# A change to a kernel

A Trainium2 kernel in raw Bass. Each change is traced through the code before it is run; then its result is given, and at the end why.

## The inputs

The reference program's inputs, by name, type and shape:

~~~text
x: float32 [3125, 48]
src: int32 [100000]
dst: int32 [100000]
edge_attr_40: float32 [100000, 40]
edge_type_8: int32 [100000]
edge_weight: float32 [100000]
edge_weight1: float32 [100000, 1]
node_type_119: int32 [3125]
node_vec: float32 [3125]
L0_gnn_Wq: float32 [4, 48, 48]
L0_gnn_gq: float32 [4, 48]
L0_gnn_bq: float32 [4, 48]
L0_gnn_Wk: float32 [4, 48, 48]
L0_gnn_gk: float32 [4, 48]
L0_gnn_bk: float32 [4, 48]
L0_gnn_Wm: float32 [4, 48, 48]
L0_gnn_Wu: float32 [4, 96, 48]
L0_gnn_go: float32 [4, 48]
L0_gnn_bo: float32 [4, 48]
L0_gnn_F1W: float32 [40, 48]
L0_gnn_F1b: float32 [48]
L0_gnn_F2W: float32 [48, 48]
L0_gnn_F2b: float32 [48]
L0_gnn_gn: float32 [48]
L0_gnn_bn: float32 [48]
L0_gnn_emb: float32 [119, 32]
L0_gnn_adapt: float32 [32, 32]
L3_gnn_weight1: float32 [8, 48, 48]
L3_gnn_weight2: float32 [8, 48, 48]
L3_gnn_bias1: float32 [48]
L3_gnn_bias2: float32 [48]
~~~

## The kernel

This version passes the check below. Parts that the changes do not touch are left out, as marked.

~~~python
import math
from contextlib import ExitStack
import numpy as np
import concourse.bass as bass
import concourse.mybir as mybir
F32 = mybir.dt.float32
BF16 = mybir.dt.bfloat16
F16 = mybir.dt.float16
I32 = mybir.dt.int32
ALU = mybir.AluOpType
ACT = mybir.ActivationFunctionType
X = mybir.AxisListType.X
P = 128
N = 3125
E = 100000
H = 48
RBF = 40
# ... lines 18 to 20 left out
NB = -(-N // P)
TAIL = N - (NB - 1) * P
EP = 125
ET = E // EP
PAIRS = NB * NB
G = 4
T = -(-(E // P + PAIRS + (G - 1) * NB) // (4 * G)) * (4 * G)
NG = T // G
PAD = 48
CW, W, NORM, SL, DL, GIDX = 50, 51, 52, 53, 54, 55
GATES = 56
RW = GATES + H
META = GATES - CW
# ... lines 34 to 40 stand in the diff
FIRST = 2048
SW = H + 1
SPB = 10
CHUNK = 50
ROW = 2 * P * NB
HOT = 3
CAP = 60.0
class Chain:
    def __init__(self, engine, sem, base=0):
        self.engine, self.sem, self.base, self.n = engine, sem, base, 0
    def note(self, instruction):
        self.n += 1
        instruction.then_inc(self.sem, 1)
    def step(self, instruction):
        self.note(instruction)
        self.engine.wait_ge(self.sem, self.base + self.n)
def sort_edges(nc, mem, io):
    KT = 20
    RT = 8
# ... lines 60 to 62 left out
    RSLOTS = 4
    STEPS = 18
    READ = RT + 1
    FR = 12
    with ExitStack() as ctx:
        def sb(name, shape, dt):
            return ctx.enter_context(nc.sbuf_tensor(name, shape, dt))
        def ps(name, shape, dt=F32):
            return ctx.enter_context(nc.psum_tensor(name, shape, dt))
        def sem(name):
            return ctx.enter_context(nc.semaphore(name))
        sblk = sb("sblk", [EP, ET], F32)
        dblk = sb("dblk", [EP, ET], F32)
# ... lines 76 to 82 left out
        def sb(name, shape, dt):
            return inner.enter_context(nc.sbuf_tensor(name, shape, dt))
# ... lines 85 to 91 left out
        turn = sb("turn", [EP, ET], F32)
# ... lines 93 to 99 left out
        tiles = sb("tiles", [NB, NB], F32)
        ends = sb("ends", [NB, NB], F32)
        rows = sb("rows", [NB, 1], F32)
        before = sb("before", [NB, 1], F32)
        base = sb("base", [NB, NB], F32)
# ... lines 105 to 109 left out
        counts = sb("counts", [NB, NB], F32)
# ... lines 111 to 132 left out
        def inner_ps(name, shape, dt=F32):
            return inner.enter_context(nc.psum_tensor(name, shape, dt))
# ... lines 135 to 138 left out
        with nc.Block() as block:
            @block.sync
            def _(sp):
# ... lines 142 to 146 left out
                whole = mem["REC"].rearrange("(p k r) w -> p k r w", p=P, r=FR)
                for k in range(T // FR):
                    sp.dma_start(whole[:, k], fill[:]).then_inc(s_filled, 16)
# ... lines 150 to 153 left out
                sp.wait_ge(s_filled, 16 * (T // FR) + 128)
            @block.gpsimd
            def _(pool):
# ... lines 157 to 160 left out
                nc.gpsimd.iota(iota25[:], [[1, NB]], base=0, channel_multiplier=0,
                               allow_small_or_imprecise_dtypes=True).then_inc(s_const, 1)
# ... lines 163 to 316 left out
                    ch.step(v.tensor_copy(mem["pair"][:, a:a + w], pair_ps[:, c, 0:w]))
                    ch.step(v.tensor_copy(mem["sblk_t"][:, a:a + w], sb_ps[:, c, 0:w]))
        inner.close()
        def sb(name, shape, dt):
            return ctx.enter_context(nc.sbuf_tensor(name, shape, dt))
        rec = sb("rec", [EP, RSLOTS, RT, RW], F32)
# ... lines 323 to 327 left out
        places = sb("places", [NB, 2, RT, 2, NB], F32)
        part = sb("part", [EP, RT, 2, NB], F32)
# ... lines 330 to 336 left out
        place = sb("place", [EP, RSLOTS, RT], I32)
# ... lines 338 to 342 left out
        s_zero = sem("s_zero")
        s_ea = [sem(f"s_ea{b}") for b in range(RSLOTS)]
        s_scat = [sem(f"s_scat{b}") for b in range(RSLOTS)]
        s_hot = sem("s_hot")
        s_meta = sem("s_meta")
        s_turned = sem("s_turned")
# ... lines 349 to 361 left out
        turned = [ps(f"turned{b}", [NB, RT, P], BF16) for b in range(2)]
# ... lines 363 to 367 left out
        with nc.Block() as block:
# ... lines 369 to 423 left out
            def _(pe):
                def lists(n, slot, first):
                    b = slot % 2
                    pe.wait_ge(s_hot, n * 2 + 2)
# ... lines 428 to 435 left out
                    last.then_inc(s_turned, 1)
                def filters(n, slot, first):
                    pe.wait_ge(s_eat[slot], loaded(n, slot, 16, RSLOTS))
                    pe.sem_inc(s_tick, 1)
# ... lines 440 to 443 left out
                def starts(n, slot, first):
                    pe.wait_ge(s_evac, n + 1)
                    pe.sem_inc(s_tick, 1)
# ... lines 447 to 463 left out
            def _(dve):
# ... lines 465 to 468 left out
                dve.wait_ge(s_zero, 1)
                def hots(n, slot, first):
                    b = slot % 2
                    cols = bass.ds(n * RT, RT)
                    iota = iota25[:].unsqueeze(1).to_broadcast([EP, RT, NB])
                    v.tensor_tensor(ohc[:, b], dblk[:, cols].unsqueeze(2).to_broadcast([EP, RT, NB]), iota,
                                    ALU.is_equal)
                    v.tensor_copy(keyp[:, b], key[:, cols]).then_inc(s_hot, 1)
                    v.tensor_tensor(ohb[:, b], sblk[:, cols].unsqueeze(2).to_broadcast([EP, RT, NB]), iota,
                                    ALU.is_equal).then_inc(s_hot, 1)
                def ranks(n, slot, first):
# ... lines 480 to 482 left out
                    if not first:
                        dve.wait_ge(s_scat[slot], loaded(n, slot, 16 * RT, RSLOTS) - 16 * RT)
                    v.tensor_copy(rec[:, slot, :, CW:GATES], meta[:, cols]).then_inc(s_meta, 1)
# ... lines 486 to 503 left out
                    dve.sem_inc(s_place, 1)
                    assert ch.n == STEPS, ch.n
                def weigh(n, slot, first):
                    dve.wait_ge(s_gate, n + 1)
                    v.tensor_tensor(rec[:, slot, :, GATES:RW], gate[:],
                                    meta[:, bass.ds(n * RT, RT), 0:1].to_broadcast([EP, RT, H]), ALU.mult
                                    ).then_inc(s_gated, 1)
                in_turns(dve, [(hots, 0), (ranks, 1), (weigh, 1)], RSLOTS, RSTEPS)
                ch = Chain(dve, s_dve2, RSTEPS * STEPS)
                place2 = mem["place2"][:]
                lane, tile = pos2[:].bitcast(I32), keyf[:].bitcast(I32)
                ch.step(v.tensor_copy(place2, pos2[:]))
                ch.note(v.tensor_scalar(lane, place2, P - 1, 2, ALU.bitwise_and, ALU.logical_shift_left))
                ch.step(v.tensor_scalar(tile, place2, 7, G - 1, ALU.logical_shift_right, ALU.bitwise_and))
# ... lines 518 to 520 left out
def constants(nc, mem):
    with nc.sbuf_tensor("diff", [P, P], F32) as diff, nc.semaphore("s_diff") as s_diff, \
            nc.semaphore("s_made") as s_made, nc.Block() as block:
        @block.gpsimd
        def _(pool):
            nc.gpsimd.iota(diff[:], [[1, P]], base=0, channel_multiplier=-1,
                           allow_small_or_imprecise_dtypes=True).then_inc(s_diff, 1)
            for name in ("iota", "iota_bf"):
                nc.gpsimd.iota(mem[name][:], [[1, P]], base=0, channel_multiplier=0,
                               allow_small_or_imprecise_dtypes=True).then_inc(s_diff, 1)
        @block.vector
        def _(dve):
            dve.wait_ge(s_diff, 3)
            for name in ("ident_bf", "ident_hf", "ident"):
                nc.vector.tensor_scalar(mem[name][:], diff[:], 0.0, None, ALU.is_equal).then_inc(s_made, 1)
            nc.vector.tensor_scalar(mem["upper"][:], diff[:], 0.0, None, ALU.is_gt).then_inc(s_made, 1)
            nc.vector.tensor_scalar(mem["lower"][:], diff[:], 0.0, None, ALU.is_lt).then_inc(s_made, 1)
            nc.vector.tensor_scalar(mem["apart"][:], diff[:], 0.0, -BIG, ALU.not_equal, ALU.mult).then_inc(s_made, 1)
# ... lines 539 to 571 stand in the diff
                ch = Chain(dve, s_tab)
# ... lines 573 to 579 stand in the diff
                ch.note(v.tensor_scalar(mem["fresh"][:], mem["goes_on"][:], 0.0, -2 * BIG, ALU.is_equal, ALU.mult))
                ch.step(v.tensor_tensor(upto[:], sblk_g[0:1].unsqueeze(1).to_broadcast([1, NB, NG]),
# ... lines 582 to 597 stand in the diff
                                               by_group(sblk)[:, :, 0], ALU.mult, ALU.add))
                blk2 = mem["blk2"][:]
                ch.step(v.tensor_scalar(blk2, blk2, float(NB - 1), None, ALU.min))
                ch.note(v.tensor_scalar(sums_at[:], blk2, float(SPB), float(512 - SPB * SW), ALU.is_ge, ALU.mult))
                ch.step(v.tensor_scalar(bank[:], blk2, float(2 * SPB), float(512 - SPB * SW), ALU.is_ge, ALU.mult))
                ch.step(v.tensor_tensor(sums_at[:], sums_at[:], bank[:], ALU.add))
# ... lines 604 to 610 stand in the diff
        hd = room.sb("hd", [P, SLOTS, G, P], BF16)
# ... lines 612 to 654 stand in the diff
                        act.wait_ge(s_sums, n - 1)
                    nc.scalar.copy(hs_wide[:, b % 2], turned[:, b, :, 2]).then_inc(s_wide, 1)
                def weighted(n, b, first):
                    act.wait_ge(s_hot, n + 1)
                    for j in range(G):
# ... lines 660 to 676 stand in the diff
                    pe.wait_ge(s_hot, n + 1)
                    if past(n, 2):
                        pe.wait_ge(s_turned, n - 1)
                    for j in range(G):
                        nc.tensor.transpose(ptr[b % 2][:, j, 0], hd[:, b, j], mem["ident_bf"][:])
                        last = nc.tensor.transpose(ptr[b % 2][:, j, 1], turned[:, b, j, 2], mem["ident_bf"][:])
                    last.then_inc(s_ptr, 1)
# ... lines 684 to 706 stand in the diff
                                               ALU.is_equal)
                    last.then_inc(s_hs, 1)
                def destinations(n, b, first):
# ... lines 710 to 731 stand in the diff
    mem = {}
    mem["REC"] = dram("REC", [T * P, RW])
    mem["REC_G"] = mem["REC"].rearrange("(g p r) w -> g p (r w)", p=P, r=G)
    mem["REC2"] = dram("REC2", [T2 * P, META - 2])
    mem["REC2_G"] = mem["REC2"].rearrange("(g p r) w -> g p (r w)", p=P, r=G)
    mem["META"] = dram("META", [EP, ET, META])
# ... lines 738 to 744 stand in the diff
        mem[name] = nc.alloc_sbuf_tensor("m_" + name, shape, dt)
    return mem
def early(nc, ctx, mem, tiles):
    for name, shape, dt in tiles:
        mem[name] = ctx.enter_context(nc.sbuf_tensor("m_" + name, shape, dt, side="right"))
def numbers(mem, n, a, b):
    return mem["REC_G"][bass.ds(n, 1)].rearrange("g p (j w) -> p (g j) w", w=RW)[:, :, a:b]
class Room:
    def __init__(self, nc, ctx, prefix):
        self.nc, self.ctx, self.prefix, self.sems = nc, ctx, prefix, []
        ctx.callback(self.clear)
    def sb(self, name, shape, dt=F32):
        return self.ctx.enter_context(self.nc.sbuf_tensor(self.prefix + name, shape, dt))
    def ps(self, name, shape, dt=F32):
        return self.ctx.enter_context(self.nc.psum_tensor(self.prefix + name, shape, dt))
    def sem(self, name):
        self.sems.append(self.nc.alloc_semaphore(self.prefix + name))
        return self.sems[-1]
# ... lines 763 to 765 left out
def in_turns(engine, stages, slots=2, count=NG):
    most = max(lag for _, lag in stages)
    def turn(n, slot):
        for stage, lag in stages:
            if isinstance(n, int):
                if 0 <= n - lag < count:
                    stage(n - lag, (n - lag) % slots, n - lag < slots)
            else:
                stage(n - lag, (slot - lag) % slots, False)
# ... lines 775 to 782 left out
def laps(engine, stages, slots=12, count=NG):
    most = max(lag for _, lag in stages)
    assert most < slots and count % slots == 0
    def turn(n, slot, lap):
        for stage, lag in stages:
            if isinstance(n, int):
                if 0 <= n - lag < count:
                    stage(n - lag, (n - lag) % slots, (n - lag) // slots)
            else:
                stage(n - lag, (slot - lag) % slots, lap if slot >= lag else lap - 1)
# ... lines 793 to 800 left out
def loaded(n, slot, each, slots):
    return each * (n // slots) + each if isinstance(n, int) else (each // slots) * (n - slot) + each
def past(n, count):
    return not isinstance(n, int) or n >= count
# ... lines 805 to 820 left out
def norm(nc, dve, ch, sc, out, x, g=None, b=None):
# ... lines 822 to 854 left out
def turn_nodes(nc, pe, x, w, banks, s_turned, s_copied, ident):
    for q in range(-(-NB // 4)):
# ... lines 857 to 860 left out
        last.then_inc(s_turned, 1)
# ... lines 862 to 868 left out
    for name, shape, dt in (("h", [P, NB, H], F32), ("x", [P, NB, H], F32), ("mult", [P, NB], F32),
                            ("logm", [P, NB], F32), ("sums", [P, NB, SW], F32),
                            ("rows", [P, 2 + 2 * LAYERS, H], F32),
                            ("nothing", [1, P], F32), ("zeros", [1, SPB * SW], F32)):
        mem[name] = nc.alloc_sbuf_tensor("m_" + name, shape, dt)
# ... lines 874 to 879 left out
        room = Room(nc, ctx, "i_")
# ... lines 881 to 887 left out
        s_zero, s_z, s_x, s_w, s_ei = (room.sem(n) for n in ("s_zero", "s_z", "s_x", "s_w", "s_ei"))
        s_turned, s_copied, s_ej, s_dve, s_clip, s_log = (
            room.sem(n) for n in ("s_turned", "s_copied", "s_ej", "s_dve", "s_clip", "s_log"))
# ... lines 891 to 929 left out
            def _(act):
                act.wait_ge(s_clip, 1)
                nc.scalar.activation(mem["logm"][:], clipped[:], ACT.Ln).then_inc(s_log, 1)
                copy_turned(nc, act, eiT, GD, banks, s_turned, s_copied)
# ... lines 934 to 950 left out
                v.tensor_scalar(clipped[:], mem["mult"][:], 1.0, None, ALU.max).then_inc(s_clip, 1)
                dve.wait_ge(s_x, 32)
                ch.note(v.tensor_tensor(gd[:, :, 0:H], mem["x"][:], per_node(mem["mult"][:], H), ALU.mult))
                ch.note(v.tensor_copy(gd[:, :, 80], mem["mult"][:]))
# ... lines 955 to 963 left out
    _, values = nc.values_load_multi_w_load_instructions(
        mem["where"][0:1, bass.ds(n * WHERE, WHERE)], engines=[nc.tensor.engine], min_val=0,
        max_val=(NB - 1) * (DW * FIRST + SW3),
        skip_runtime_bounds_check_because="tile_tables works them out from blocks below NB")
    return values
def first_places(pe, mem, values):
    first = pe.snap(values[0] >> 11)
    at = [v.with_bounds(min_val=0, max_val=(NB - 1) * DW) for v in (first, *values[1:])]
    for j in range(2):
        for base in mem["table_d_at"]:
# ... lines 974 to 978 left out
        for base in mem["table_d_at"]:
            pe.to_reg(at[j] * 2 + base)
    for base in mem["table_s_at"]:
# ... lines 982 to 984 left out
    _, values = nc.values_load_multi_w_load_instructions(
        mem["spot"][0:1, bass.ds(n * G, G)], engines=[nc.tensor.engine], min_val=0, max_val=3 * 512 - SW,
        skip_runtime_bounds_check_because="tile_tables works them out from blocks below NB")
# ... lines 988 to 990 left out
        last = nc.tensor.matmul(out, hot, table[k][:, bass.ds(at, w)], start=(k == 0), stop=(k == 2))
# ... lines 992 to 994 left out
        last = nc.tensor.matmul(sums[:, c, 0:SPB * SW], mem["nothing"][:], mem["zeros"][:], start=True, stop=False,
                                skip_group_check=True)
# ... lines 997 to 1003 left out
        ch.step(v.tensor_copy(mem["sums"][:, c * SPB:c * SPB + n], sums[:, c, 0:n * SW].rearrange(
            "p (c w) -> p c w", w=SW)))
def gate_pass(nc, mem):
    SLOTS = 12
    KEPT = 4
    with ExitStack() as ctx:
        room = Room(nc, ctx, "g_")
        rec = room.sb("rec", [P, SLOTS, G, RW - CW])
# ... lines 1012 to 1026 left out
        sums = [room.ps(f"sums{b}", [P, 512]) for b in range(2)]
# ... lines 1028 to 1031 left out
            def _(sp):
                def load(n, b, lap):
                    if past(n, SLOTS):
                        sp.wait_ge(s_msg, n - (SLOTS - 1))
                    sp.dma_start(rec[:, b], numbers(mem, n, CW, RW)).then_inc(s_in[b], 16)
                    if past(n, SLOTS):
                        sp.wait_ge(s_agg, n - (SLOTS - 1))
                    sp.dma_start(hot[:, b].rearrange("p g k c -> p (g k c)"),
                                 mem["OHT"][bass.ds(n, 1)].rearrange("g p w -> p (g w)")).then_inc(s_in[b], 16)
                laps(sp, [(load, 0)], SLOTS)
# ... lines 1042 to 1122 left out
                add_groups(nc, dve, ch, mem, parts, mem["goes_on"][:])
def after_gate(nc, mem):
    with ExitStack() as ctx:
        room = Room(nc, ctx, "ag_")
# ... lines 1127 to 1131 left out
            def _(act):
                norm_root(nc, act, sc, 1)
            @block.vector
            def _(dve):
                v = nc.vector
                ch = Chain(dve, s_dve)
                ch.step(v.tensor_scalar(total[:], mem["sums"][:, :, H], 1e-8, None, ALU.max))
                ch.step(v.reciprocal(total[:], total[:]))
                ch.step(v.tensor_tensor(mem["h"][:], mem["sums"][:, :, 0:H], per_node(total[:], H), ALU.mult))
                ch.step(v.tensor_tensor(mem["h"][:], mem["h"][:], mem["x"][:], ALU.add))
                norm(nc, dve, ch, sc, mem["h"][:], mem["h"][:], mem["rows"][:, 0], mem["rows"][:, 1])
def attention_tables(nc, mem, io, layer):
    with ExitStack() as ctx:
        room = Room(nc, ctx, f"t{layer}_")
        hT = room.sb("hT", [H, NB * P])
        w = room.sb("w", [H, 2 * H])
        rows = room.sb("rows", [P, 4, H])
# ... lines 1149 to 1152 left out
        s_w, s_dve, s_turned, s_copied, s_qk = (room.sem(n) for n in ("s_w", "s_dve", "s_turned", "s_copied", "s_qk"))
# ... lines 1154 to 1158 left out
            def _(sp):
                sp.dma_start(w[:, 0:H], io["L0_gnn_Wq"][layer]).then_inc(s_w, 16)
                sp.dma_start(w[:, H:2 * H], io["L0_gnn_Wk"][layer]).then_inc(s_w, 16)
                for k, name in enumerate(("gq", "bq", "gk", "bk")):
                    sp.dma_start(rows[:, k], io["L0_gnn_" + name][layer].partition_broadcast(P)).then_inc(s_w, 16)
            @block.scalar
            def _(act):
                copy_turned(nc, act, hT, H, banks, s_turned, s_copied)
                norm_root(nc, act, sc, 1)
                norm_root(nc, act, sc, 2)
            @block.tensor
            def _(pe):
                turn_nodes(nc, pe, mem["h"], H, banks, s_turned, s_copied, mem["ident"][:])
                pe.wait_ge(s_copied, QUADS)
                pe.wait_ge(s_w, 96)
                for c in range(NB):
                    last = nc.tensor.matmul(qk[:, c // 5, (c % 5) * 2 * H:(c % 5 + 1) * 2 * H],
                                            hT[:, c * P:(c + 1) * P], w[:], start=True, stop=True)
                last.then_inc(s_qk, 1)
# ... lines 1178 to 1197 left out
    SLOTS = 12
    KEPT = 4
    with ExitStack() as ctx:
        room = Room(nc, ctx, f"s{layer}_")
        rec = room.sb("rec", [P, SLOTS, G, SW])
# ... lines 1203 to 1225 left out
        sums = room.ps("sums", [P, 512])
# ... lines 1227 to 1230 left out
            def _(sp):
                def load(n, b, lap):
                    if past(n, SLOTS):
                        sp.wait_ge(s_raw, n - (SLOTS - 1))
                    sp.dma_start(rec[:, b], numbers(mem, n, 0, SW)).then_inc(s_in[b], 16)
                    if past(n, SLOTS):
                        sp.wait_ge(s_agg, n - (SLOTS - 1))
                    sp.dma_start(hot[:, b].rearrange("p g k c -> p (g k c)"),
                                 mem["OHT"][bass.ds(n, 1)].rearrange("g p w -> p (g w)")).then_inc(s_in[b], 16)
                laps(sp, [(load, 0)], SLOTS)
# ... lines 1241 to 1333 left out
                def products(n, b, lap):
                    dve.wait_ge(s_key, n + 1)
                    v.tensor_tensor(prod[:], key[:], gotq[b % 2][:], ALU.mult).then_inc(s_prod, 1)
# ... lines 1337 to 1359 left out
            def _(act):
                act.wait_ge(s_scale, 1)
                nc.scalar.activation(scale, scale, ACT.Exp).then_inc(s_exp, 1)
# ... lines 1363 to 1373 left out
                ch.step(v.tensor_tensor(scale[:, 0], scale[:, 0], mem["goes_on"][:], ALU.mult))
# ... lines 1375 to 1377 left out
def add_groups(nc, dve, ch, mem, parts, carry):
    v = nc.vector
    last = []
    for w in range(SW):
        ch.note(v.tensor_tensor_scan(parts[:, w], carry, parts[:, w], 0.0, ALU.mult, ALU.add))
        if w % 6 == 2 and len(last) < NB:
            c = len(last)
            _, at = nc.values_load_multi_w_load_instructions(
                mem["last"][0:1, c:min(c + G, NB)], engines=[dve.engine], min_val=0, max_val=NG - 1,
                skip_runtime_bounds_check_because="tile_tables counts the groups of a block")
            last += list(at)
    dve.wait_ge(ch.sem, ch.base + ch.n)
    for c in range(NB):
        ch.note(v.tensor_copy(mem["sums"][:, c], parts[:, :, bass.ds(last[c], 1)].rearrange("p w o -> p (w o)")))
    dve.wait_ge(ch.sem, ch.base + ch.n)
def update(nc, mem, io, layer):
    with ExitStack() as ctx:
        room = Room(nc, ctx, f"u{layer}_")
# ... lines 1396 to 1403 left out
        s_w, s_dve, s_turned, s_copied, s_turned2, s_copied2, s_mean, s_m, s_mc, s_z = (
            room.sem(n) for n in ("s_w", "s_dve", "s_turned", "s_copied", "s_turned2", "s_copied2", "s_mean", "s_m",
# ... lines 1406 to 1410 left out
        with nc.Block() as block:
            @block.sync
            def _(sp):
                sp.dma_start(wm[:], io["L0_gnn_Wm"][layer]).then_inc(s_w, 16)
                sp.dma_start(wu[:], io["L0_gnn_Wu"][layer].rearrange("(k p) n -> p k n", p=H)).then_inc(s_w, 16)
            @block.scalar
            def _(act):
                copy_turned(nc, act, hT, H, banks, s_turned, s_copied)
                copy_turned(nc, act, mT, H, banks, s_turned2, s_copied2)
                for q in range(QUADS):
                    n = min(4, NB - 4 * q) * P
                    act.wait_ge(s_m, q + 1)
                    nc.scalar.copy(aT[:, 4 * q * P:4 * q * P + n], mbank[q % 2][:, 0:n]).then_inc(s_mc, 1)
                norm_root(nc, act, sc, 1)
# ... lines 1425 to 1445 left out
            def _(dve):
                v = nc.vector
                ch = Chain(dve, s_dve)
                ch.step(v.tensor_scalar(den[:], mem["sums"][:, :, H], 1e-10, None, ALU.add))
                ch.step(v.reciprocal(den[:], den[:]))
                v.tensor_tensor(mean[:], mem["sums"][:, :, 0:H], per_node(den[:], H), ALU.mult).then_inc(s_mean, 1)
# ... lines 1452 to 1462 left out
        room = Room(nc, ctx, f"r{k}_")
# ... lines 1464 to 1467 left out
            def _(act):
                norm_root(nc, act, sc, 1)
            @block.vector
            def _(dve):
                ch = Chain(dve, s_dve)
                ch.step(nc.vector.tensor_tensor(mem["x"][:], mem["x"][:], add, ALU.add))
                norm(nc, dve, ch, sc, out, mem["x"][:])
def propagate(nc, mem, half, steps, degrees, chunks):
    SLOTS = 3
# ... lines 1477 to 1479 left out
    SIDE = P // 2
# ... lines 1481 to 1485 left out
    with ExitStack() as ctx:
        room = Room(nc, ctx, f"p{half}_")
# ... lines 1488 to 1491 left out
        add = room.sb("add", [P, EVEN * P])
# ... lines 1493 to 1495 left out
        s_row = [room.sem(f"s_row{u}") for u in range(SLOTS)]
        s_held = [room.sem(f"s_held{r}") for r in range(len(HELD))]
        s_used, s_f, s_dve, s_deg, s_root, s_x, s_up, s_back, s_sum = (
            room.sem(n) for n in ("s_used", "s_f", "s_dve", "s_deg", "s_root", "s_x", "s_up", "s_back", "s_sum"))
        s_tick = room.sem("s_tick")
        s_chunk = [room.sem(f"s_chunk{b}") for b in range(2)]
        s_second = [room.sem(f"s_second{b}") for b in range(2)]
        moved = nodes(mem["sums"][0:EP])
        numbers_of = [moved[:, b * CHUNK * META:(b + 1) * CHUNK * META].rearrange("p (t w) -> p t w", w=META)
                      for b in range(2)]
# ... lines 1506 to 1512 stand in the diff
            n = len(blocks(q, 0)) * P
            return slice(0, P if len(blocks(q, 1)) else SIDE), slice(q * 512, q * 512 + n), n
        with nc.Block() as block:
            @block.sync
            def _(sp):
                with sp.Fori(0, rounds) as k:
                    for m, s in enumerate(PASSING):
                        sp.wait_ge(s_used, k * len(PASSING) + m + 1)
                        sp.dma_start(row[:, m % SLOTS], rows[s, :, half]).then_inc(s_row[m % SLOTS], 16)
            @block.gpsimd
            def _(pool):
# ... lines 1524 to 1530 left out
                for n in range(len(chunks)):
# ... lines 1532 to 1535 left out
                    pool.sem_inc(s_tick, 1)
                    for t in range(CHUNK):
                        nc.gpsimd.indirect_dma_start(
                            out=mem["REC2"], out_offset=bass.IndirectOffsetOnAxis(ap=places_of[b][:, t:t + 1], axis=0),
                            in_=numbers_of[b][:, t, NORM - CW:META], in_offset=None).then_inc(s_second[b], 16)
# ... lines 1541 to 1543 left out
            def _(pe):
# ... lines 1545 to 1551 left out
                pe.sem_inc(s_used, SLOTS)
                def products(k, s):
# ... lines 1554 to 1556 left out
                    else:
                        m = PASSING.index(s)
                        source = row[:, m % SLOTS]
                        pe.wait_ge(s_row[m % SLOTS], k * (16 * LAPS) + 16 * (m // SLOTS) + 16)
# ... lines 1561 to 1563 left out
                    for q in range(FOURS):
                        for odd in range(2):
                            n = len(blocks(q, odd))
                            if n:
                                at = (8 * q + odd) * P
# ... lines 1569 to 1577 left out
                with pe.Fori(0, rounds) as k:
                    for s in range(NB):
                        products(k, s)
                    for g, own in enumerate(HALVES):
                        pe.wait_ge(s_up, k * FOURS + own[-1] // 8 + 1)
                        pe.sem_inc(s_tick, 1)
                        for odd in range(2):
                            at = odd * SIDE
# ... lines 1586 to 1591 left out
            def _(act):
                for r, s in enumerate(HELD):
                    act.dma_start(held[:, r], rows[s, :, half]).then_inc(s_held[r], 16)
                def take_back(k):
                    for g, own in enumerate(HALVES):
                        for odd in range(2):
                            n = len(own[odd::2])
                            act.wait_ge(s_back, k * BACKS + 2 * g + odd + 1)
                            nc.scalar.copy(feats[:, own[odd]:own[odd] + 2 * n - 1:2, 0:H],
                                           back[:, g, odd, 0:n * H].rearrange("p (c w) -> p c w", w=H)).then_inc(s_f, 1)
# ... lines 1602 to 1610 left out
            def _(dve):
# ... lines 1612 to 1621 left out
                for odd in range(2):
                    for q in range(FOURS):
                        n = len(blocks(q, odd)) * P
                        if n:
                            dve.wait_ge(s_x, odd * FOURS + q + 1)
# ... lines 1627 to 1681 left out
        room = Room(nc, ctx, "q_")
# ... lines 1683 to 1688 left out
        s_w, s_turned, s_copied, s_h1, s_h1c, s_h2, s_h2c, s_out = (
            room.sem(n) for n in ("s_w", "s_turned", "s_copied", "s_h1", "s_h1c", "s_h2", "s_h2c", "s_out"))
# ... lines 1691 to 1694 left out
            def _(sp):
                sp.dma_start(w1[:], io["L3_gnn_weight1"].rearrange("r i j -> i r j")).then_inc(s_w, 16)
                sp.dma_start(w2[:], io["L3_gnn_weight2"].rearrange("r i j -> i r j")).then_inc(s_w, 16)
                sp.dma_start(b1[:], io["L3_gnn_bias1"].rearrange("(p o) -> p o", o=1)).then_inc(s_w, 16)
                sp.wait_ge(s_h2c, RELS)
                sp.dma_start(mem["H2"].rearrange("(c p) w -> p c w", p=P), h2[:]).then_inc(s_out, 16)
                sp.wait_ge(s_out, 16)
# ... lines 1702 to 1739 left out
            def _(dve):
                for r in range(RELS):
                    dve.wait_ge(s_h2, r + 1)
                    for c in range(3):
                        n = min(SPB, NB - c * SPB)
                        last = nc.vector.tensor_copy(h2[:, c * SPB:c * SPB + n, r * H:(r + 1) * H],
                                                     h2p[r % 2][:, c, 0:n * H].rearrange("p (c w) -> p c w", w=H))
                    last.then_inc(s_h2c, 1)
def relation_pass(nc, mem):
    SLOTS = 6
    with ExitStack() as ctx:
        room = Room(nc, ctx, "l_")
        rec = room.sb("rec", [P, SLOTS, G, GATES - NORM])
# ... lines 1753 to 1757 left out
        s_msg, s_agg, s_dve, s_zero, s_tick = (room.sem(n) for n in ("s_msg", "s_agg", "s_dve", "s_zero", "s_tick"))
        sums = room.ps("sums", [P, 3, 512])
        table = mem["H2"].rearrange("n (r w) -> (n r) w", w=H)
        with nc.Block() as block:
            @block.sync
            def _(sp):
                def load(n, b, lap):
                    if past(n, SLOTS):
                        sp.wait_ge(s_msg, n - (SLOTS - 1))
                    sp.dma_start(rec[:, b], mem["REC2_G"][bass.ds(n, 1)].rearrange("g p (j w) -> p (g j) w", w=META - 2)).then_inc(s_in[b], 16)
                laps(sp, [(load, 0)], SLOTS, NG2)
            @block.gpsimd
            def _(pool):
                def rows(n, b, lap):
# ... lines 1772 to 1774 left out
                    pool.sem_inc(s_tick, 1)
# ... lines 1776 to 1783 left out
            def _(pe):
                def add(n, b, lap):
                    pe.wait_ge(s_msg, n + 1)
                    at = spots(nc, mem, n)
# ... lines 1788 to 1793 left out
            def _(dve):
                v = nc.vector
                v.memset(msg[:], 0.0).then_inc(s_zero, 1)
                dve.wait_ge(s_zero, 1)
                def messages(n, b, lap):
# ... lines 1799 to 1802 left out
                    ch.note(v.tensor_tensor(oh[:, b], mem["iota"][:].unsqueeze(1).to_broadcast([P, G, P]),
                                            rec[:, b, :, DL - NORM:DL - NORM + 1].to_broadcast([P, G, P]), ALU.is_equal))
# ... lines 1805 to 1807 left out
                    dve.sem_inc(s_msg, 1)
# ... lines 1809 to 1812 left out
def finish(nc, mem, io, out):
    with ExitStack() as ctx:
        room = Room(nc, ctx, "f_")
        b2 = room.sb("b2", [P, H])
        result = room.sb("result", [P, NB, H])
        s_w, s_dve, s_done, s_out = (room.sem(n) for n in ("s_w", "s_dve", "s_done", "s_out"))
        sc = NormScratch(room)
        body = (NB - 1) * P
        with nc.Block() as block:
            @block.sync
            def _(sp):
                sp.dma_start(b2[:], io["L3_gnn_bias2"].partition_broadcast(P)).then_inc(s_w, 16)
                sp.wait_ge(s_done, 1)
                sp.dma_start(out[0:body].rearrange("(c p) f -> p c f", p=P), result[:, 0:NB - 1]).then_inc(s_out, 16)
                sp.dma_start(out[body:N], result[0:TAIL, NB - 1]).then_inc(s_out, 16)
                sp.wait_ge(s_out, 32)
            @block.scalar
            def _(act):
                norm_root(nc, act, sc, 1)
            @block.vector
            def _(dve):
                v = nc.vector
                ch = Chain(dve, s_dve)
                dve.wait_ge(s_w, 16)
                ch.step(v.tensor_tensor(mem["h"][:], mem["sums"][:, :, 0:H], per_feature(b2[:]), ALU.add))
                ch.step(v.scalar_tensor_tensor(mem["x"][:], mem["h"][:], 0.0, mem["x"][:], ALU.max, ALU.add))
                norm(nc, dve, ch, sc, result[:], mem["x"][:])
                dve.sem_inc(s_done, 1)
def gnn_stack(nc, io, out):
    mem = scratch(nc)
    constants(nc, mem)
    with ExitStack() as ctx:
# ... lines 1845 to 1851 stand in the diff
        start_nodes(nc, mem, io, tables)
        gate_pass(nc, mem)
        after_gate(nc, mem)
        for layer in range(LAYERS):
            attention_tables(nc, mem, io, layer)
            attention_pass(nc, mem, layer)
            update(nc, mem, io, layer)
# ... lines 1859 to 1870 left out
def kernel(**inputs):
    import concourse.bacc as bacc
    from concourse.bass_utils import run_bass_kernel_spmd
    nc = bacc.Bacc("TRN2", target_bir_lowering=False, num_devices=1)
    arrays, io = {}, {}
    for name in INS:
        a = np.ascontiguousarray(inputs[name])
        arrays["in_" + name] = a
        io[name] = nc.dram_tensor("in_" + name, a.shape, mybir.dt.from_np(a.dtype), kind="ExternalInput").ap()
    turned = np.ascontiguousarray(arrays["in_edge_attr_40"].reshape(EP, ET, RBF).transpose(2, 1, 0))
# ... lines 1881 to 1886 left out
~~~

## The check

Each version is built for the chip and then run in the instruction-level simulator with its race detector on. The run must end, and the outputs must be finite and agree with the reference within bounds. A version can fail by a data race, a semaphore race, a deadlock, NaN or inf, wrong values, a read of memory that it has not written, or a refusal by the build. The simulator fills memory that was never written with NaN and refuses most reads of bytes that still belong to an earlier tile.

## Change 1, to the kernel above

~~~diff
--- before.py
+++ after.py
@@ -34,7 +34,7 @@
 BIG = 2.0 ** 100
 DW = 98
 SW3 = 49
-SPARE = 4 * G
+KEEP = 64
 T2 = -(-(E // P + NB) // (6 * G)) * (6 * G)
 NG2 = T2 // G
 WHERE = G
@@ -539,33 +539,26 @@
             nc.vector.memset(mem["cap"][:], CAP).then_inc(s_made, 1)
             dve.wait_ge(s_made, 7)
 def tile_tables(nc, mem):
-    for name, shape, dt in (("where", [1, NG * WHERE], I32), ("spot", [1, T2], I32), ("goes_on", [P, NG], F32),
+    for name, shape, dt in (("where", [1, NG * WHERE], I32), ("row_at", [1, NG * G], I32), ("spot", [1, T2], I32), ("goes_on", [P, NG], F32),
                             ("fresh", [P, NG], F32), ("last", [1, NB], I32)):
         mem[name] = nc.alloc_sbuf_tensor("m_" + name, shape, dt)
     with ExitStack() as ctx:
         def sb(name, shape, dt=F32):
             return ctx.enter_context(nc.sbuf_tensor(name, shape, dt))
-        is_last = sb("is_last", [1, T])
-        spare = sb("spare", [1, T])
-        real = sb("real", [1, T])
-        entry = sb("entry", [1, T])
+        odd = sb("odd", [1, T])
+        odd_i = sb("odd_i", [1, T], I32)
         dblk = sb("dblk_t", [1, T])
         sblk = sb("sblk_c", [1, T])
         sums_at = sb("sums_at", [1, T2])
         bank = sb("bank", [1, T2])
         upto = sb("upto", [1, NB, NG])
         groups = sb("groups", [1, NB])
-        s_iota = ctx.enter_context(nc.semaphore("s_iota"))
         s_tab = ctx.enter_context(nc.semaphore("s_tab"))
         pair = mem["pair"][0:1, :]
         where = mem["where"][:].rearrange("o (g k) -> o g k", k=WHERE)
         def by_group(row):
             return row[:].rearrange("o (g j) -> o g j", j=G)
         with nc.Block() as block:
-            @block.gpsimd
-            def _(pool):
-                nc.gpsimd.iota(spare[:], [[0, T // SPARE], [1, SPARE]], base=NB * ROW, channel_multiplier=0,
-                               allow_small_or_imprecise_dtypes=True).then_inc(s_iota, 1)
             @block.vector
             def _(dve):
                 v = nc.vector
@@ -573,7 +566,6 @@
                 ch.note(v.memset(mem["keep"][:, 0:1], 0.0))
                 ch.note(v.tensor_tensor(mem["keep"][:, 1:T], mem["pair"][:, 1:T], mem["pair"][:, 0:T - 1],
                                         ALU.is_equal))
-                ch.note(v.memset(is_last[:], 0.0))
                 sblk_g = mem["sblk_t"][:].rearrange("p (g j) -> p g j", j=G)[:, :, 0]
                 ch.note(v.memset(mem["goes_on"][:, 0:1], 0.0))
                 ch.step(v.tensor_tensor(mem["goes_on"][:, 1:NG], sblk_g[:, 1:NG], sblk_g[:, 0:NG - 1], ALU.is_equal))
@@ -582,16 +574,16 @@
                                         mem["iota"][0:1, 0:NB].unsqueeze(2).to_broadcast([1, NB, NG]), ALU.is_le))
                 ch.step(v.tensor_reduce(groups[:], upto[:], X, ALU.add))
                 ch.step(v.tensor_scalar(mem["last"][:], groups[:], 1.0, None, ALU.subtract))
+                ch.note(v.tensor_copy(odd_i[:], mem["sblk_t"][0:1, :]))
+                ch.step(v.scalar_tensor_tensor(dblk[:], mem["sblk_t"][0:1, :], -float(NB), pair, ALU.mult, ALU.add))
+                ch.note(v.tensor_scalar(sblk[:], mem["sblk_t"][0:1, :], 1.0, float(KEEP), ALU.max, ALU.mult))
+                ch.step(v.tensor_scalar(odd_i[:], odd_i[:], 1, None, ALU.bitwise_and))
+                ch.step(v.tensor_copy(odd[:], odd_i[:]))
+                row_at = mem["row_at"][:].rearrange("o (g j) -> o g j", j=G)
+                ch.step(v.scalar_tensor_tensor(odd[:], odd[:], float(NB), dblk[:], ALU.mult, ALU.add))
+                ch.note(v.tensor_copy(row_at[:, :, 1:G], by_group(odd)[:, :, 1:G]))
+                ch.step(v.tensor_tensor(row_at[:, :, 0], by_group(odd)[:, :, 0], by_group(sblk)[:, :, 0], ALU.add))
                 ch.step(v.tensor_scalar(sblk[:], mem["sblk_t"][0:1, :], float(NB - 1), None, ALU.min))
-                ch.step(v.tensor_tensor(is_last[:, 0:T - 1], pair[:, 1:T], pair[:, 0:T - 1], ALU.not_equal))
-                ch.step(v.scalar_tensor_tensor(real[:], pair, float(PAIRS), is_last[:], ALU.is_lt, ALU.mult))
-                dve.wait_ge(s_iota, 1)
-                ch.step(v.scalar_tensor_tensor(entry[:], sblk[:], float(ROW - NB), pair, ALU.mult, ALU.add))
-                ch.step(v.tensor_tensor(entry[:], entry[:], spare[:], ALU.subtract))
-                ch.step(v.tensor_tensor(entry[:], entry[:], real[:], ALU.mult))
-                ch.step(v.tensor_tensor(entry[:], entry[:], spare[:], ALU.add))
-                ch.step(v.tensor_copy(mem["entry"][:], entry[:]))
-                ch.step(v.scalar_tensor_tensor(dblk[:], mem["sblk_t"][0:1, :], -float(NB), pair, ALU.mult, ALU.add))
                 ch.step(v.tensor_scalar(where[:, :, 1:G], by_group(dblk)[:, :, 1:G], float(DW), None, ALU.mult))
                 ch.step(v.tensor_scalar(sblk[:], sblk[:], float(SW3), None, ALU.mult))
                 ch.step(v.scalar_tensor_tensor(where[:, :, 0], by_group(dblk)[:, :, 0], float(DW * FIRST),
@@ -604,7 +596,8 @@
                 ch.step(v.scalar_tensor_tensor(sums_at[:], blk2, float(SW), sums_at[:], ALU.mult, ALU.add))
                 ch.step(v.tensor_copy(mem["spot"][:], sums_at[:]))
 def adjacency(nc, mem):
-    SLOTS = 4
+    SLOTS = 6
+    SUMS = 3
     with ExitStack() as ctx:
         room = Room(nc, ctx, "a_")
         rec = room.sb("rec", [P, SLOTS, G, META])
@@ -612,43 +605,49 @@
         hs_wide = room.sb("hs_wide", [P, 2, G, P])
         hd_weighted = room.sb("hd_weighted", [P, 2, G, P])
         turned = room.sb("turned", [P, SLOTS, G, HOT, P], BF16)
-        acc = room.sb("acc", [P, SLOTS * G, 2 * P])
+        acc = room.sb("acc", [P, 2, 2 * NB, P])
         ptr = [room.ps(f"ptr{b}", [P, G, 2, P], BF16) for b in range(2)]
-        sums = [room.ps(f"sums{b}", [P, G, 2 * P]) for b in range(2)]
-        s_rec, s_oht, s_out = ([room.sem(f"{name}{b}") for b in range(SLOTS)] for name in ("s_rec", "s_oht", "s_out"))
+        sums = [room.ps(f"sums{b}", [P, G, 2 * P]) for b in range(SUMS)]
+        s_rec, s_oht = ([room.sem(f"{name}{b}") for b in range(SLOTS)] for name in ("s_rec", "s_oht"))
         s_second = room.sem("s_second")
         s_weighted = room.sem("s_weighted")
-        s_hs, s_wide, s_hot, s_ptr, s_sums, s_turned, s_acc, s_init = (
-            room.sem(n) for n in ("s_hs", "s_wide", "s_hot", "s_ptr", "s_sums", "s_turned", "s_acc", "s_init"))
-        def store(engine, tiles):
-            def stage(n, b, first):
-                _, at = nc.values_load_multi_w_load_instructions(
-                    mem["entry"][0:1, bass.ds(n * G + tiles[0], len(tiles))], engines=[engine.engine], min_val=0,
-                    max_val=NB * ROW + SPARE - 1,
-                    skip_runtime_bounds_check_because="tile_tables takes them from pairs and spare places")
-                for k, j in enumerate(tiles):
-                    engine.wait_ge(s_acc, n * G + (j + 1))
-                    place = mem["ADJ"][bass.ds(at[k], ROW)].rearrange("(p h d) c -> p h d c", p=P, h=2)
-                    engine.dma_start(place[:, :, 0], acc[:, b * G + j].rearrange("p (h c) -> p h c", h=2)
-                                     ).then_inc(s_out[b], 16)
-            return stage
+        s_hs, s_wide, s_hot, s_ptr, s_sums, s_turned, s_acc = (
+            room.sem(n) for n in ("s_hs", "s_wide", "s_hot", "s_ptr", "s_sums", "s_turned", "s_acc"))
+        s_zero, s_row, s_kept = (room.sem(n) for n in ("s_zero", "s_row", "s_kept"))
         with nc.Block() as block:
             @block.gpsimd
             def _(pool):
+                nc.gpsimd.memset(acc[:].rearrange("p h k c -> p (h k c)"), 0.0).then_inc(s_zero, 1)
                 nc.gpsimd.dma_start(mem["META"], mem["meta"][:]).then_inc(s_second, 16)
                 nc.gpsimd.dma_start(mem["PLACE2"], mem["place2"][:]).then_inc(s_second, 16)
+                pool.wait_ge(s_zero, 1)
+                pool.sem_inc(s_kept, 1)
+                whole = mem["ADJ"].rearrange("(s p h d) c -> s p h d c", s=NB, p=P, h=2)
+                for s in range(NB):
+                    _, last = nc.values_load_multi_w_load_instructions(
+                        mem["last"][0:1, s:s + 1], engines=[pool.engine], min_val=0, max_val=NG - 1,
+                        skip_runtime_bounds_check_because="tile_tables counts the groups of a block")
+                    group = pool.snap(last[0] & 511).with_bounds(min_val=0, max_val=NG - 1)
+                    pool.wait_ge(s_acc, group * G + G)
+                    nc.gpsimd.dma_start(whole[s], acc[:, :, (s % 2) * NB:(s % 2 + 1) * NB]).then_inc(s_row, 16)
+                    pool.wait_ge(s_row, 16 * (s + 1))
+                    pool.sem_inc(s_kept, 1)
                 pool.wait_ge(s_second, 32)
             @block.sync
             def _(sp):
-                in_turns(sp, [(store(sp, (0, 1, 2, 3)), 0)], SLOTS)
+                def load(n, b, first):
+                    if not first:
+                        sp.wait_ge(s_weighted, n - (SLOTS - 1))
+                    sp.dma_start(rec[:, b], numbers(mem, n, CW, GATES)).then_inc(s_rec[b], 16)
+                def store_turned(n, b, first):
+                    sp.wait_ge(s_turned, n + 1)
+                    sp.dma_start(mem["OHT"][bass.ds(n, 1)].rearrange("g p c -> p (g c)"),
+                                 turned[:, b].rearrange("p g k c -> p (g k c)")).then_inc(s_oht[b], 16)
+                in_turns(sp, [(load, 0), (store_turned, 4)], SLOTS)
                 for b in range(SLOTS):
-                    sp.wait_ge(s_out[b], 16 * G * NG // SLOTS)
+                    sp.wait_ge(s_oht[b], 16 * NG // SLOTS)
             @block.scalar
             def _(act):
-                def load(n, b, first):
-                    if not first:
-                        act.wait_ge(s_weighted, n - 3)
-                    act.dma_start(rec[:, b], numbers(mem, n, CW, GATES)).then_inc(s_rec[b], 16)
                 def widen(n, b, first):
                     act.wait_ge(s_hs, n + 1)
                     if past(n, 2):
@@ -660,17 +659,12 @@
                         last = nc.scalar.activation(hd_weighted[:, b % 2, j], hd[:, b, j], ACT.Copy,
                                                     scale=rec[:, b, j, W - CW:W - CW + 1])
                     last.then_inc(s_weighted, 1)
-                def store_turned(n, b, first):
+                def take_turned(n, b, first):
                     act.wait_ge(s_ptr, n + 1)
                     if not first:
                         act.wait_ge(s_oht[b], loaded(n, b, 16, SLOTS) - 16)
                     nc.scalar.copy(turned[:, b, :, 0:2], ptr[b % 2][:]).then_inc(s_turned, 1)
-                    act.wait_ge(s_turned, n + 1)
-                    act.dma_start(mem["OHT"][bass.ds(n, 1)].rearrange("g p c -> p (g c)"),
-                                  turned[:, b].rearrange("p g k c -> p (g k c)")).then_inc(s_oht[b], 16)
-                in_turns(act, [(load, 0), (widen, 2), (weighted, 2), (store_turned, 3)], SLOTS)
-                for b in range(SLOTS):
-                    act.wait_ge(s_oht[b], 16 * NG // SLOTS)
+                in_turns(act, [(widen, 0), (weighted, 0), (take_turned, 1)], SLOTS)
             @block.tensor
             def _(pe):
                 def turn(n, b, first):
@@ -684,23 +678,25 @@
                 def products(n, b, first):
                     pe.wait_ge(s_wide, n + 1)
                     pe.wait_ge(s_weighted, n + 1)
-                    if past(n, 2):
-                        pe.wait_ge(s_acc, G * (n - 1))
+                    if past(n, SUMS):
+                        pe.wait_ge(s_acc, G * (n - (SUMS - 1)))
                     for j in range(G):
-                        nc.tensor.matmul(sums[b % 2][:, j, 0:P], turned[:, b, j, 2], hd[:, b, j], start=True, stop=True)
-                        last = nc.tensor.matmul(sums[b % 2][:, j, P:2 * P], hs_wide[:, b % 2, j],
+                        nc.tensor.matmul(sums[b % SUMS][:, j, 0:P], turned[:, b, j, 2], hd[:, b, j], start=True,
+                                         stop=True)
+                        last = nc.tensor.matmul(sums[b % SUMS][:, j, P:2 * P], hs_wide[:, b % 2, j],
                                                 hd_weighted[:, b % 2, j], start=True, stop=True)
                     last.then_inc(s_sums, 1)
                 in_turns(pe, [(turn, 0), (products, 0)], SLOTS)
             @block.vector
             def _(dve):
                 v = nc.vector
+                at = {}
                 def column(b, j, at):
                     return rec[:, b, j, at - CW:at - CW + 1]
                 def sources(n, b, first):
                     dve.wait_ge(s_rec[b], loaded(n, b, 16, SLOTS))
                     if not first:
-                        dve.wait_ge(s_sums, n - 3)
+                        dve.wait_ge(s_sums, n - (SLOTS - 1))
                         dve.wait_ge(s_oht[b], loaded(n, b, 16, SLOTS) - 16)
                     for j in range(G):
                         last = v.tensor_scalar(turned[:, b, j, 2], mem["iota_bf"][:], column(b, j, SL), None,
@@ -710,22 +706,29 @@
                     for j in range(G):
                         last = v.tensor_scalar(hd[:, b, j], mem["iota_bf"][:], column(b, j, DL), None, ALU.is_equal)
                     last.then_inc(s_hot, 1)
+                def rows(n, b, first):
+                    _, values = nc.values_load_multi_w_load_instructions(
+                        mem["row_at"][0:1, bass.ds(n * G, G)], engines=[dve.engine], min_val=0,
+                        max_val=KEEP * NB + 2 * NB - 1,
+                        skip_runtime_bounds_check_because="tile_tables works them out from blocks below NB")
+                    kept = dve.snap((values[0] >> 6) & 31).with_bounds(min_val=1, max_val=NB)
+                    first_row = dve.snap(values[0] - kept * KEEP)
+                    at[b] = kept, [v.with_bounds(min_val=0, max_val=2 * NB - 1) for v in (first_row, *values[1:])]
                 def add_up(j):
                     def stage(n, b, first):
+                        kept, places = at[b]
                         if j == 0:
+                            dve.wait_ge(s_kept, kept)
                             dve.wait_ge(s_sums, n + 1)
-                            if not first:
-                                dve.wait_ge(s_out[b], loaded(n, b, 16 * G, SLOTS) - 16 * G)
                         if j > 0 or past(n, 1):
                             dve.wait_ge(s_acc, n * G + j)
-                        slot = b * G + j
-                        v.scalar_tensor_tensor(acc[:, slot], acc[:, (slot - 1) % (SLOTS * G)],
-                                               mem["keep"][:, bass.ds(n * G + j, 1)], sums[b % 2][:, j],
+                        place = acc[:, :, bass.ds(places[j], 1)].rearrange("p h k c -> p h (k c)")
+                        v.scalar_tensor_tensor(place, place, mem["keep"][:, bass.ds(n * G + j, 1)],
+                                               sums[b % SUMS][:, j].rearrange("p (h c) -> p h c", h=2),
                                                ALU.mult, ALU.add).then_inc(s_acc, 1)
                     return stage
-                v.memset(acc[:, SLOTS * G - 1], 0.0).then_inc(s_init, 1)
-                dve.wait_ge(s_init, 1)
-                in_turns(dve, [(sources, 0), (add_up(0), 2), (destinations, 0), (add_up(1), 2), (add_up(2), 2), (add_up(3), 2)], SLOTS)
+                in_turns(dve, [(sources, 0), (rows, 2), (add_up(0), 2), (destinations, 0), (add_up(1), 2),
+                               (add_up(2), 2), (add_up(3), 2)], SLOTS)
 def scratch(nc):
     def dram(name, shape, dt=F32):
         return nc.dram_tensor(name, shape, dt, kind="Internal").ap()
@@ -738,7 +741,7 @@
     mem["PLACE2"] = dram("PLACE2", [EP, ET], I32)
     mem["OHT"] = dram("OHT", [NG, P, G * HOT * P], BF16)
     mem["H2"] = dram("H2", [NB * P, RELS * H])
-    mem["ADJ"] = dram("ADJ", [(NB + 2) * ROW, P])
+    mem["ADJ"] = dram("ADJ", [NB * ROW, P])
     for name, shape, dt in (("ident_bf", [P, P], BF16), ("ident_hf", [P, P], F16), ("ident", [P, P], F32),
                             ("apart", [P, P], BF16), ("upper", [P, P], F32), ("lower", [P, P], F32),
                             ("iota", [P, P], F32), ("iota_bf", [P, P], BF16), ("cap", [P, G], F32)):
@@ -1506,7 +1509,7 @@
         places_of = [moved[:, (2 * META + b) * CHUNK:(2 * META + b + 1) * CHUNK].bitcast(I32) for b in range(2)]
         acc = room.ps("acc", [P, FOURS, 512])
         back = room.ps("back", [P, 2, 2, 512])
-        rows = mem["ADJ"][0:NB * ROW].rearrange("(s p h d) c -> s p h (d c)", s=NB, p=P, h=2)
+        rows = mem["ADJ"].rearrange("(s p h d) c -> s p h (d c)", s=NB, p=P, h=2)
         def blocks(q, odd):
             return range(4 * q, min(4 * q + 4, ODD if odd else EVEN))
         def four(q):
@@ -1845,7 +1848,7 @@
         early(nc, ctx, mem, (("pair", [P, T], F32), ("sblk_t", [P, T], F32), ("meta", [EP, ET, META], F32),
                              ("place2", [EP, ET], I32), ("blk2", [1, T2], F32)))
         sort_edges(nc, mem, io)
-        early(nc, ctx, mem, (("keep", [P, T], F32), ("entry", [1, T], I32)))
+        early(nc, ctx, mem, (("keep", [P, T], F32),))
         tile_tables(nc, mem)
         adjacency(nc, mem)
     with ExitStack() as tables:
~~~

### Trace

1. Hunks in order.
 - Constants: `SPARE` goes, `KEEP = 64` arrives.
 - `tile_tables`: `row_at` [1, NG*G] I32 is new. `is_last`, `spare`, `real`, `entry` and the gpsimd iota with `s_iota` go. `odd` and `odd_i` are new.
 - `adjacency`: `SLOTS` 4 to 6, `SUMS = 3`; `acc` becomes [P, 2, 2*NB, P]; `s_out` and `s_init` go; `s_zero`, `s_row`, `s_kept` arrive.
 - gpsimd zeroes `acc` and stores one whole row of blocks at a time. sync takes the `rec` loads and `OHT` stores. scalar keeps only compute.
 - PE and vector waits use SLOTS and SUMS. Vector gains `rows` and accumulates in place.
 - `scratch`, `propagate`, `early`: ADJ shrinks to NB*ROW and `entry` goes.

2. Numbers. NB = 25, T = ceil((781+625+75)/16)*16 = 1488, NG = 372. 372 / 6 = 62 laps, no remainder. `b % 2` and `b % SUMS` both stay consistent over 6 slots, since 2 and 3 divide 6.

3. PSUM. Each `ptr` is 4*2*128*2 = 2048 bytes, one bank, two of them. Each `sums` is 4*256*4 = 4096 bytes, two banks, three of them. That totals 8 banks, exactly the 8 of 2 KiB that the Trainium skill's "PSUM — Partial Sum Buffer" gives. One matmul writes 128 columns inside one bank.

4. SBUF in `adjacency`: `acc` 51200, `turned` 18432, `hd` 6144, `hs_wide` and `hd_weighted` 4096 each, `rec` 576, so about 84 KB. With `meta` 19200, three T rows of 5952, and the tables, the sum stays near 150 KB. This fits. `row_at` also stays for later phases (5952 bytes); the totals there cannot be formed from the printed lines.

5. Table arithmetic. `dblk` = pair - 25*s = d. `odd` = 25*(s&1) + d, within 0..49. Column 0 adds max(s,1)*64. For s = 24, d = 3 the value is 1536+3; `(values[0] >> 6) & 31` = 24, and the remainder is 3. Even if padding has s = 25, the low part stays below 64 and kept = 25. `odd_i` is written by a noted copy; does the later bitwise op read it early? The `step` after it waits for the full count, so it does not. `sblk` at the max/mult is noted, and later steps cover it before the read and before its overwrite.

6. Row handshake. gpsimd waits `s_zero`, then `s_kept` = 1; after row s lands it is s+2. Block s reuses half s%2 of row s-2, so it needs s_kept >= s, and `dve.wait_ge(s_kept, kept)` asks max(s,1). For s = 0 and 1 it asks 1, the zeroing. For s = 2 it asks 2, row 0 stored. For s = 24 it asks 24, row 22 stored. gpsimd waits `s_acc` for `group * G + G`, the row's last tile, and the DMA is waited with `s_row` at 16*(s+1). The vector accumulate waits `s_acc` at n*G+j before each tile, so the in-place read of the previous tile is ordered. First tiles multiply old finite data by keep = 0, and `acc` was memset.

7. Could the new queues deadlock? sync does load(n), then store_turned(n-4). Load n waits `s_weighted` >= n-5, which needs weighted(n-6). sources(n) needs the OHT store of n-6, issued at sync turn n-2 after load n-2, which needs only weighted(n-8). No cycle appears.

8. PE: products(n) waits `s_acc` at G*(n-2), which means add_up(3) of n-3 is done, and n-3 was the last user of that `sums` buffer. The sources wait `s_sums` >= n-5 covers products(n-6), which read `turned[:, b, j, 2]` and `hd`. These hold.

9. Waits on the per-slot DMA semaphores: `dve.wait_ge(s_rec[b], loaded(n, b, 16, SLOTS))`. What does `loaded` give for 6 slots? For an int n: 16*(n//6)+16, right. Otherwise: `(each // slots) * (n - slot) + each` = (16 // 6)*(n - slot) + 16 = 2*(n - slot) + 16. With n = 6q + slot this is 12q + 16, while load q of the slot brings the semaphore to 16q + 16.
 With the old 4 slots it was 4*4q + 16 = 16q + 16, exact. The function is not in the diff.

10. Does the non-int branch run? `in_turns` has `stage(n - lag, (slot - lag) % slots, False)` for a non-int n, and `past` tests the same case. The loop lines themselves are left out, but that branch serves a hardware loop over the middle turns; 372 turns leave it many laps.

11. By hand, slot 0, in the loop:
 - q = 1, n = 6: waits 28; the previous load left 32 - 16 = 16, so part of load 1 must land, though only 12 of 16.
 - q = 2: waits 40 against a full 48.
 - q = 3: waits 52 against 64; the previous load left 48.
 - q = 4, n = 24: waits 64; load 3 already left 64. The wait asks nothing of load 4.
 - q = 30: waits 376; 480 was already reached a lap before.
 The Trainium skill's "DMA: Bandwidth & Descriptors" says only the full 16 shows that all data landed. From q = 4 even an all-at-once increment does not help.

12. Does another line order `rec` reads after the load? In `sources` the other waits are `s_sums` (PE) and `s_oht[b]`. The sync store of n-6 sits at turn n-2, before load n is issued. So `v.tensor_scalar(... column(b, j, SL) ...)` reads `rec[:, b]` while `sp.dma_start(rec[:, b], ...)` of the same n can be in flight or not issued. `destinations` and `weighted` read `rec` on the strength of the same wait. Nothing orders DMA write and vector read.

13. The OHT side: `loaded(n, b, 16, SLOTS) - 16` gives 12q where 16q is needed. At q = 4 it asks 48, met by the third store, while the fourth (n-6) may still read `turned[:, b]` as `sources` and `take_turned` write it. This is a second race of the same kind. The final waits, 16*372//6 = 992 = 16*62, are correct.

14. Low waits never hang, and the last int turns use the exact form. Wrong values could follow, but the race detector meets the unordered rec access first. A semaphore-race report is the main alternative, since 28, 40 and 52 fall between multiples of 16. Forecast: a data race between the `rec` load and its vector readers, with `turned` second.

Verdict before the run: it fails with a data race (chance of passing: 4 in 100).

### Result

The version failed with a semaphore race.

~~~text
SemaphoreRace: DVE (I-3969) waits for semaphore $149 a_s_rec0 >= 40, which can be met part-way through SP (I-2707) (incremented it to 48): on hardware the wait may pass before all of it has landed.
~~~

## Trying a fix

Steps 9 and 11 found it: the rule asks 40 of `a_s_rec0` at q = 2, where SP's load reaches 48. A repair must count whole laps exactly. `laps` already supplies that number; step 13's `s_oht` waits in `sources` and `take_turned` need it too.

~~~diff
--- before.py
+++ after.py
@@ -660,10 +660,10 @@
                                                     scale=rec[:, b, j, W - CW:W - CW + 1])
                     last.then_inc(s_weighted, 1)
-                def take_turned(n, b, first):
+                def take_turned(n, b, lap):
                     act.wait_ge(s_ptr, n + 1)
-                    if not first:
-                        act.wait_ge(s_oht[b], loaded(n, b, 16, SLOTS) - 16)
+                    if past(n, SLOTS):
+                        act.wait_ge(s_oht[b], lap * 16)
                     nc.scalar.copy(turned[:, b, :, 0:2], ptr[b % 2][:]).then_inc(s_turned, 1)
-                in_turns(act, [(widen, 0), (weighted, 0), (take_turned, 1)], SLOTS)
+                laps(act, [(widen, 0), (weighted, 0), (take_turned, 1)], SLOTS)
             @block.tensor
             def _(pe):
@@ -694,9 +694,9 @@
                 def column(b, j, at):
                     return rec[:, b, j, at - CW:at - CW + 1]
-                def sources(n, b, first):
-                    dve.wait_ge(s_rec[b], loaded(n, b, 16, SLOTS))
-                    if not first:
+                def sources(n, b, lap):
+                    dve.wait_ge(s_rec[b], lap * 16 + 16)
+                    if past(n, SLOTS):
                         dve.wait_ge(s_sums, n - (SLOTS - 1))
-                        dve.wait_ge(s_oht[b], loaded(n, b, 16, SLOTS) - 16)
+                        dve.wait_ge(s_oht[b], lap * 16)
                     for j in range(G):
                         last = v.tensor_scalar(turned[:, b, j, 2], mem["iota_bf"][:], column(b, j, SL), None,
@@ -728,6 +728,6 @@
                                                ALU.mult, ALU.add).then_inc(s_acc, 1)
                     return stage
-                in_turns(dve, [(sources, 0), (rows, 2), (add_up(0), 2), (destinations, 0), (add_up(1), 2),
-                               (add_up(2), 2), (add_up(3), 2)], SLOTS)
+                laps(dve, [(sources, 0), (rows, 2), (add_up(0), 2), (destinations, 0), (add_up(1), 2),
+                           (add_up(2), 2), (add_up(3), 2)], SLOTS)
 def scratch(nc):
     def dram(name, shape, dt=F32):
~~~

Each record wait becomes 16q + 16 and each reuse wait 16q, the exact totals of whole DMAs. The 372 turns divide by 6 and the largest lag is 2, so the assertion in `laps` holds. Its loop lines are left out, and `relation_pass` already calls it with 6 slots. The remaining risks are registers on the vector engine, and a fault in the new row handshake that the first one hid; both look smaller than the cure. Chance of passing: 80 in 100.

The patched version passed the check.

The pass confirms that exact whole-lap thresholds for `rec` and `OHT` clear the message and that no second fault showed; the version was not run on a chip. It does not prove the `s_oht` waits of `sources` and `take_turned` one by one. The patch cures the fault, adds no order beyond the DMA waited for, and gives up nothing of the change. `loaded` still rounds `each // slots` down; an exact-division assertion there would guard later callers.

## Why change 1 failed

A wait on a DMA's semaphore that only a DMA not yet waited for can meet has to ask for the total of whole DMAs. The Trainium skill's "DMA: Bandwidth & Descriptors" gives the ground: each engine that takes part posts its own +1, and an intermediate value does not tell which bytes landed. Before the change, `SLOTS = 4` divided 16. A chip could be harmed too: from q = 4 the wait asks nothing of load q (not run).

The trace in hindsight. Steps 9 to 11 found the cause and even wrote 40 against 48. Step 14 then chose the wrong report: "the race detector meets the unordered rec access first". It assumed without checking that the readers of `rec` are unordered from the first faulty trip.

Step 11's figures contradict that. At q = 2 the semaphore stands at 32 before load 2, so the wait for 40 can be met only by load 2. With the increment counted whole, the read comes after the load. The access loses all ordering only at 12q + 16 <= 16q, from q = 4. The threshold that falls inside an increment comes two laps earlier, at the wait itself.

Step 12, "can be in flight or not issued", is too broad for the same reason: not issued holds only from q = 4. Step 11 places q = 1 in the loop, asking 28. The message names 40, so q = 1 was likely an integer trip with the exact formula.

The second fault, in step 13, is real by the same arithmetic (12q against 16q). The patched version does not have it.

To carry over. When a slot count changes, recompute each DMA wait whose formula divides by it for the first laps of the loop. A threshold between multiples of 16 that only a DMA not yet waited for can meet is a semaphore race at that wait, possibly laps before the data access itself loses its order.
